# A change to a kernel

A Trainium2 kernel in Tile for eight cores. Each change is traced through the code before it is run; then its result is given, and at the end why.

## The reference

~~~python
import numpy as np
import jax
import jax.numpy as jnp
def _softmax(x, axis=-1):
    return jax.nn.softmax(x, axis=axis)
def _gelu(x):
    return jax.nn.gelu(x, approximate=True)
def _silu(x):
    return jax.nn.silu(x)
def _sigmoid(x):
    return jax.nn.sigmoid(x)
def _layernorm(x, axis=-1, eps=1e-05):
    m = jnp.mean(x, axis=axis, keepdims=True)
    v = jnp.var(x, axis=axis, keepdims=True)
    return (x - m) / jnp.sqrt(v + eps)
def _scatter_add(tgt, idx, src, axis=0):
    return tgt.at[idx].add(src)
def _segment_sum(src, seg, n):
    return jax.ops.segment_sum(src, seg, n)
kernel_name = 'mk_sandwich_d1_jaxref_r4_9d0476'
def setup_float32(seed: int=0):
    np.random.seed(seed)
    _w = jnp.asarray
    def _L0_attn_setup():
        import math
        import jax, jax.numpy as jnp
        import numpy as np
        N_HEAD = 16
        def _reference_tuple_inner(x, W_dq, W_uq, W_dkv, W_uk, W_uv, W_o):
            B, T, C = x.shape
            nh = N_HEAD
            hs = C // nh
            kvl = W_dkv.shape[0]
            k_eff = (W_dq.T @ W_uq.T @ W_uk).reshape(nh, hs, kvl)
            v_eff = (W_uv.T @ W_o.T).reshape(kvl, nh, hs).transpose(1, 0, 2)
            c_kv = x @ W_dkv.T
            q = (x @ W_dq.T @ W_uq.T).reshape(B, T, nh, hs).transpose(0, 2, 1, 3)
            q_lat = jnp.einsum('bhtd,hdl->bhtl', q, k_eff)
            attn = jnp.einsum('bhtl,bsl->bhts', q_lat, c_kv) / math.sqrt(hs)
            causal_mask = jnp.triu(jnp.ones((T, T), bool), k=1)
            attn = jnp.where(causal_mask[None, None], -jnp.inf, attn)
            attn = jax.nn.softmax(attn, axis=-1)
            ctx = jnp.einsum('bhts,bsl->bhtl', attn, c_kv)
            y = jnp.einsum('bhtl,hld->bhtd', ctx, v_eff).transpose(0, 2, 1, 3).reshape(B, T, C)
            return (y, c_kv)
        key = jax.random.key(0)
        ks = jax.random.split(key, 7)
        B, T, C = (4, 512, 256)
        QL, KVL = (64, 64)
        s = 0.02
        return {'x': jax.random.normal(ks[0], (B, T, C), jnp.float32), 'W_dq': jax.random.normal(ks[1], (QL, C), jnp.float32) * s, 'W_uq': jax.random.normal(ks[2], (C, QL), jnp.float32) * s, 'W_dkv': jax.random.normal(ks[3], (KVL, C), jnp.float32) * s, 'W_uk': jax.random.normal(ks[4], (C, KVL), jnp.float32) * s, 'W_uv': jax.random.normal(ks[5], (C, KVL), jnp.float32) * s, 'W_o': jax.random.normal(ks[6], (C, C), jnp.float32) * s}
    _L0_attn_in = _L0_attn_setup()
    def _L0_ffn_setup():
        import jax, jax.numpy as jnp
        import numpy as np
        E, K, D, F = (8, 2, 256, 1024)
        EPS = 1e-06
        B, S = (2, 256)
        key = jax.random.key(0)
        ks = jax.random.split(key, 6)
        s_in = 1.0 / np.sqrt(D)
        s_mid = 1.0 / np.sqrt(F)
        return {'x': jax.random.normal(ks[0], (B, S, D), dtype=jnp.float32), 'Wg': jax.random.normal(ks[1], (D, E), dtype=jnp.float32) * s_in, 'gamma': jnp.ones((E, D), dtype=jnp.float32), 'beta': jnp.zeros((E, D), dtype=jnp.float32), 'W1': jax.random.normal(ks[2], (E, D, F), dtype=jnp.float32) * s_in, 'b1': jnp.zeros((E, F), dtype=jnp.float32), 'W2': jax.random.normal(ks[3], (E, F, D), dtype=jnp.float32) * s_mid, 'b2': jnp.zeros((E, D), dtype=jnp.float32)}
    _L0_ffn_in = _L0_ffn_setup()
    _d = {'L0_attn_x': _L0_attn_in['x'], 'L0_attn_W_dq': _L0_attn_in['W_dq'], 'L0_attn_W_uq': _L0_attn_in['W_uq'], 'L0_attn_W_dkv': _L0_attn_in['W_dkv'], 'L0_attn_W_uk': _L0_attn_in['W_uk'], 'L0_attn_W_uv': _L0_attn_in['W_uv'], 'L0_attn_W_o': _L0_attn_in['W_o'], 'L0_ffn_Wg': _L0_ffn_in['Wg'], 'L0_ffn_gamma': _L0_ffn_in['gamma'], 'L0_ffn_beta': _L0_ffn_in['beta'], 'L0_ffn_W1': _L0_ffn_in['W1'], 'L0_ffn_b1': _L0_ffn_in['b1'], 'L0_ffn_W2': _L0_ffn_in['W2'], 'L0_ffn_b2': _L0_ffn_in['b2']}
    _x0 = _d['L0_attn_x']
    _d['L0_attn_x'] = jax.random.normal(jax.random.fold_in(jax.random.key(0), 1), (4, 1024, 256), dtype=_x0.dtype)
    del _x0
    return _d
def reference_float32(L0_attn_x, L0_attn_W_dq, L0_attn_W_uq, L0_attn_W_dkv, L0_attn_W_uk, L0_attn_W_uv, L0_attn_W_o, L0_ffn_Wg, L0_ffn_gamma, L0_ffn_beta, L0_ffn_W1, L0_ffn_b1, L0_ffn_W2, L0_ffn_b2):
    def _L0_attn_ref(x, W_dq, W_uq, W_dkv, W_uk, W_uv, W_o):
        import math
        import jax, jax.numpy as jnp
        import numpy as np
        N_HEAD = 16
        def _reference_tuple_inner(x, W_dq, W_uq, W_dkv, W_uk, W_uv, W_o):
            B, T, C = x.shape
            nh = N_HEAD
            hs = C // nh
            kvl = W_dkv.shape[0]
            k_eff = (W_dq.T @ W_uq.T @ W_uk).reshape(nh, hs, kvl)
            v_eff = (W_uv.T @ W_o.T).reshape(kvl, nh, hs).transpose(1, 0, 2)
            c_kv = x @ W_dkv.T
            q = (x @ W_dq.T @ W_uq.T).reshape(B, T, nh, hs).transpose(0, 2, 1, 3)
            q_lat = jnp.einsum('bhtd,hdl->bhtl', q, k_eff)
            attn = jnp.einsum('bhtl,bsl->bhts', q_lat, c_kv) / math.sqrt(hs)
            causal_mask = jnp.triu(jnp.ones((T, T), bool), k=1)
            attn = jnp.where(causal_mask[None, None], -jnp.inf, attn)
            attn = jax.nn.softmax(attn, axis=-1)
            ctx = jnp.einsum('bhts,bsl->bhtl', attn, c_kv)
            y = jnp.einsum('bhtl,hld->bhtd', ctx, v_eff).transpose(0, 2, 1, 3).reshape(B, T, C)
            return (y, c_kv)
        return _reference_tuple_inner(x, W_dq, W_uq, W_dkv, W_uk, W_uv, W_o)[0]
    def _L0_ffn_ref(x, Wg, gamma, beta, W1, b1, W2, b2):
        import jax, jax.numpy as jnp
        import numpy as np
        E, K, D, F = (8, 2, 256, 1024)
        EPS = 1e-06
        B, S = (2, 256)
        orig_shape = x.shape
        xf = x.reshape(-1, orig_shape[-1])
        scores = xf @ Wg
        w, idx = jax.lax.top_k(scores, K)
        w = jax.nn.softmax(w, axis=-1)
        mu = jnp.mean(xf, axis=-1, keepdims=True)
        var = jnp.var(xf, axis=-1, keepdims=True)
        xhat = (xf - mu) * jax.lax.rsqrt(var + EPS)
        normed = xhat[None, :, :] * gamma[:, None, :] + beta[:, None, :]
        h = jax.nn.relu(jnp.einsum('end,edf->enf', normed, W1) + b1[:, None, :])
        out = jnp.einsum('enf,efd->end', h, W2) + b2[:, None, :] + xf[None, :, :]
        cw = jnp.sum(w[..., None] * jax.nn.one_hot(idx, E, dtype=w.dtype), axis=1)
        y = jnp.einsum('ne,end->nd', cw, out)
        return y.reshape(orig_shape)
    x = L0_attn_x
    x = x + _layernorm(_L0_attn_ref(_layernorm(x, axis=-1), L0_attn_W_dq, L0_attn_W_uq, L0_attn_W_dkv, L0_attn_W_uk, L0_attn_W_uv, L0_attn_W_o), axis=-1)
    x = x + _layernorm(_L0_ffn_ref(_layernorm(x, axis=-1), L0_ffn_Wg, L0_ffn_gamma, L0_ffn_beta, L0_ffn_W1, L0_ffn_b1, L0_ffn_W2, L0_ffn_b2), axis=-1)
    return x
_drawn_inputs = setup_float32
def setup_float32(seed=0):
    import zlib
    import numpy as np
    out = dict(_drawn_inputs(seed))
    spreads = {'L0_ffn_gamma': (1.0, 0.2),
     'L0_ffn_beta': (0.0, 0.348),
     'L0_ffn_b1': (0.0, 0.338),
     'L0_ffn_b2': (0.0, 0.289)}
    factors = {'L0_attn_W_dq': 8.0, 'L0_attn_W_uq': 8.0, 'L0_attn_W_uk': 8.0}
    for name, (base, spread) in spreads.items():
        noise = np.random.default_rng([zlib.crc32(name.encode()), seed]).standard_normal(out[name].shape)
        drawn = base * np.exp(spread * noise) if base else spread * noise
        out[name] = jnp.asarray(drawn.astype(out[name].dtype))
    for name, factor in factors.items():
        out[name] = (out[name] * factor).astype(out[name].dtype)
    return out
def setup_inputs():
    return {k: jnp.asarray(v).astype(jnp.bfloat16) for k, v in setup_float32(0).items()}
def reference(**inputs):
    out = reference_float32(**{k: v.astype(jnp.float32) for k, v in inputs.items()})
    return jax.tree.map(lambda v: v.astype(jnp.bfloat16), out)
~~~

## The kernel

This version passes the check below.

~~~python
import itertools
import numpy as np
import ml_dtypes
import concourse.bass as bass
from concourse import mybir
F32 = mybir.dt.float32
BF16 = mybir.dt.bfloat16
F16 = mybir.dt.float16
ALU = mybir.AluOpType
ACTF = mybir.ActivationFunctionType
AX = mybir.AxisListType
def input_shard_spec():
    return {"L0_attn_x": (("core_a", "core_b"), None, None)}
def kernel(tc, ins, outs):
    nc = tc.nc
    out = outs[0]
    x = ins["L0_attn_x"]
    NE, D, FF = 8, 256, 1024
    C = 112
    p_idx = np.arange(128)
    blk_np = np.repeat((p_idx[:, None] % 64 // 16 == np.arange(4)[None, :])[:, :, None], 128, axis=2)
    blk_np = blk_np.reshape(128, 512).astype(np.float16)
    dm = np.zeros((2, 128, 128), np.float32)
    for hh in range(2):
        dm[hh] = np.where(p_idx[None, :] <= 2 * (p_idx[:, None] % 64) + hh, 0.0, -60000.0)
    dm_np = dm.astype(np.float16)
    tri_np = (p_idx[:, None] < p_idx[None, :]).astype(np.float32)
    pack_np = np.concatenate(
        [tri_np, np.ones((128, 128)), np.tile(np.arange(1, C + 1)[None, :], (128, 1))],
        axis=1,
    ).astype(ml_dtypes.bfloat16)
    dmq_np = np.zeros((2, 128, 1792), np.float32)
    for hh in range(2):
        dmq_np[hh] = np.where(np.arange(1792)[None, :] - 768 <= 2 * p_idx[:, None] + hh, 0.0, -1e30)
    dmq_d = nc.inline_tensor(dmq_np.astype(ml_dtypes.bfloat16), name="c_dmq")
    pack_d = nc.inline_tensor(pack_np, name="c_pack")
    blk_d = nc.inline_tensor(blk_np, name="c_blk")
    dm_d = nc.inline_tensor(dm_np, name="c_dm")
    half = nc.sync.partition_id() % 2
    half_pe = nc.tensor.partition_id() % 2
    with tc.block(schedule_with_timeline_sim=True):
        with (
            tc.sbuf_pool(name="const", bufs=1) as cp,
            tc.sbuf_pool(name="work", bufs=2) as wp,
            tc.sbuf_pool(name="prob", bufs=3) as pp,
            tc.psum_pool(name="ps_s", bufs=2) as ps_s,
            tc.psum_pool(name="ps_o", bufs=2) as ps_o,
            tc.psum_pool(name="ps_m", bufs=1) as ps_m,
            tc.psum_pool(name="ps_f", bufs=1) as ps_f,
        ):
            x_sb = cp.tile([128, 8, 256], BF16, name="x_sb")
            x_own = cp.tile([128, 4, 256], BF16, name="x_own")
            xv = x[0].rearrange("(t p) c -> p t c", p=128)
            nc.sync.dma_start(out=x_sb[:, 0:2, :], in_=xv[:, 0:2, :])
            wdq = cp.tile([64, 256], BF16, name="wdq")
            wdkv = cp.tile([64, 256], BF16, name="wdkv")
            wuq = cp.tile([128, 2, 64], BF16, name="wuq")
            wuk = cp.tile([128, 2, 64], BF16, name="wuk")
            wuv = cp.tile([128, 2, 64], BF16, name="wuv")
            wo = cp.tile([128, 2, 256], BF16, name="wo")
            ident_t = cp.tile([128, 128], BF16, name="ident")
            ident = ident_t[:]
            pack = cp.tile([128, 256 + C], BF16, name="pack")
            tri = pack[:, 0:128]
            ones = pack[:, 128:256]
            iota1 = pack[:, 256 : 256 + C]
            blk = cp.tile([128, 4, 128], F16, name="blk")
            dmask = cp.tile([128, 128], F16, name="dmask")
            xo = x[0].rearrange("(j p h) c -> h p j c", p=128, h=2)
            nc.sync.dma_start(out=wdkv[:], in_=ins["L0_attn_W_dkv"][:])
            nc.sync.dma_start(out=wdq[:], in_=ins["L0_attn_W_dq"][:])
            nc.sync.dma_start(out=wuq[:], in_=ins["L0_attn_W_uq"][:].rearrange("(a p) l -> p a l", p=128))
            nc.sync.dma_start(out=wuk[:], in_=ins["L0_attn_W_uk"][:].rearrange("(a p) l -> p a l", p=128))
            nc.sync.dma_start(out=blk[:], in_=blk_d[:].rearrange("p (i q) -> p i q", i=4))
            nc.sync.dma_start(out=x_sb[:, 2:4, :], in_=xv[:, 2:4, :])
            nc.sync.dma_start(out=dmask[:], in_=dm_d[bass.ds(half, 1), :, :].squeeze(0))
            nc.sync.dma_start(out=wuv[:], in_=ins["L0_attn_W_uv"][:].rearrange("(a p) l -> p a l", p=128))
            nc.sync.dma_start(out=wo[:], in_=ins["L0_attn_W_o"][:].rearrange("(a p) l -> p a l", p=128))
            nhalf = cp.tile([128, 8], F32, name="nhalf")
            nc.gpsimd.memset(nhalf[:], -0.5)
            warm = cp.tile([128, 1], F32, name="warm")
            nc.scalar.activation(warm[:], nhalf[:, 0:1], ACTF.Exp)
            dcol = cp.tile([128, 128], F32, name="dcol")
            nc.gpsimd.iota(
                dcol[:], pattern=[[1, 128]], base=0, channel_multiplier=-1, allow_small_or_imprecise_dtypes=True
            )
            nc.vector.tensor_scalar(ident, dcol[:], 0.0, None, ALU.is_equal)
            wg = cp.tile([128, 2, 8], BF16, name="wg")
            nc.sync.dma_start(out=wg[:], in_=ins["L0_ffn_Wg"][:].rearrange("(a p) e -> p a e", p=128))
            vecs = cp.tile([128, 128], BF16, name="vecs")
            nc.gpsimd.memset(vecs[:], 0.0)
            nc.sync.dma_start(out=vecs[0:16, :], in_=ins["L0_ffn_gamma"][:].rearrange("e (a p) -> (e a) p", p=128))
            nc.sync.dma_start(out=vecs[16:32, :], in_=ins["L0_ffn_beta"][:].rearrange("e (a p) -> (e a) p", p=128))
            nc.sync.dma_start(out=vecs[32:96, :], in_=ins["L0_ffn_b1"][:].rearrange("e (a p) -> (e a) p", p=128))
            b2 = cp.tile([8, 256], BF16, name="b2")
            nc.sync.dma_start(out=b2[:], in_=ins["L0_ffn_b2"][:])
            nc.sync.dma_start(out=x_sb[:, 4:8, :], in_=xv[:, 4:8, :])
            nc.sync.dma_start(out=x_own[:], in_=xo[bass.ds(half, 1), :, :, :].squeeze(0))
            nc.sync.dma_start(out=pack[:], in_=pack_d[:])
            w1 = cp.tile([128, NE, 2, FF], BF16, name="w1")
            w2 = cp.tile([128, NE, 8, D], BF16, name="w2")
            for e in range(NE):
                nc.sync.dma_start(out=w1[:, e], in_=ins["L0_ffn_W1"][e].rearrange("(a p) f -> p a f", p=128))
                nc.sync.dma_start(out=w2[:, e], in_=ins["L0_ffn_W2"][e].rearrange("(a p) d -> p a d", p=128))
            ident16 = cp.tile([128, 128], F16, name="ident16")
            nc.vector.tensor_scalar(ident16[:], dcol[:], 0.0, None, ALU.is_equal)
            v_aug = cp.tile([128, 8, 16, 17], BF16, name="v_aug")
            nc.gpsimd.memset(v_aug[:, :, :, 16:17], 1.0)
            def rpow(dst, src, eps):
                n = src.shape[-1]
                t = wp.tile([128, 8], F32, name="rp_t")
                nc.vector.tensor_scalar(t[:, 0:n], src, eps, None, ALU.add)
                nc.gpsimd.tensor_tensor(dst, t[:, 0:n], nhalf[:, 0:n], ALU.pow)
            with tc.high_priority(offset=-3000):
                wz = cp.tile([128, 128], BF16, name="wz")
                nc.vector.memset(wz[:], 0.0)
                wu = ps_o.tile([128, 128], F32, name="o")
                for _ in range(100):
                    nc.tensor.matmul(wu[:], lhsT=wz[:], rhs=wz[:], start=True, stop=True)
            wT = cp.tile([128, 2, 128], BF16, name="wT")
            pw = ps_f.tile([128, 2, 128], BF16, tag="f")
            for a in range(2):
                nc.tensor.transpose(pw[:, a, 0:64], wdq[:, a * 128 : (a + 1) * 128], ident[0:64, 0:64])
                nc.tensor.transpose(pw[:, a, 64:128], wdkv[:, a * 128 : (a + 1) * 128], ident[0:64, 0:64])
            nc.scalar.copy(wT[:], pw[:])
            wuqT = cp.tile([64, 2, 128], BF16, name="wuqT")
            pu = ps_m.tile([64, 2, 128], BF16, tag="m")
            for a in range(2):
                nc.tensor.transpose(pu[:, a, :], wuq[:, a, :], ident)
            nc.scalar.copy(wuqT[:], pu[:])
            z16 = cp.tile([64, 64], F16, name="z16")
            pz = ps_f.tile([64, 64], F32, tag="f")
            for a in range(2):
                nc.tensor.matmul(pz[:], lhsT=wuq[:, a, :], rhs=wuk[:, a, :], start=(a == 0), stop=(a == 1))
            nc.scalar.copy(z16[:], pz[:])
            mk = cp.tile([64, 256], F16, name="mk")
            pm = ps_m.tile([64, 256], F32, tag="m")
            nc.tensor.matmul(pm[:], lhsT=z16[:], rhs=wdq[:], start=True, stop=True)
            nc.scalar.copy(mk[:], pm[:])
            woT = cp.tile([128, 2, 256], BF16, name="woT")
            veff = cp.tile([64, 256], F16, name="veff")
            def prep_veff():
                pwo = ps_f.tile([128, 2, 256], BF16, tag="f")
                for a in range(2):
                    for b in range(2):
                        nc.tensor.transpose(pwo[:, a, b * 128 : (b + 1) * 128], wo[:, b, a * 128 : (a + 1) * 128], ident)
                nc.scalar.copy(woT[:], pwo[:])
                pv = ps_m.tile([64, 256], F32, tag="m")
                for a in range(2):
                    nc.tensor.matmul(pv[:], lhsT=wuv[:, a, :], rhs=woT[:, a, :], start=(a == 0), stop=(a == 1))
                nc.scalar.copy(veff[:], pv[:])
            vecT = cp.tile([128, 96], F32, name="vecT")
            gbT = cp.tile([128, 2, 2, 8], F32, name="gbT")
            def prep_vecs():
                pvt = ps_f.tile([128, 128], BF16, tag="f")
                nc.tensor.transpose(pvt[:], vecs[:], ident)
                nc.vector.tensor_copy(vecT[:], pvt[:, 0:96])
                nc.gpsimd.tensor_copy(gbT[:], vecT[:, 0:32].rearrange("p (n e a) -> p n a e", n=2, a=2))
            kT = cp.tile([128, 2, 1024], F16, name="kT")
            qm_all = cp.tile([128, 4, 2, 4, 128], F16, name="qm_all")
            def prep(j):
                on_act = nc.scalar.copy
                on_dve = nc.vector.tensor_copy
                early = on_act if j < 2 else on_dve
                h = wp.tile([128, 2, 256], F16, name="h")
                mv = wp.tile([128, 2, 2], F32, name="mv")
                rs = wp.tile([128, 2], F32, name="rs")
                for u in range(2):
                    st = wp.tile([128, 6], F32, name="st")
                    nc.vector.bn_stats(out=st[:], in_=x_sb[:, 2 * j + u, :])
                    nc.vector.bn_aggr(out=mv[:, u, :], in_=st[:])
                rpow(rs[:], mv[:, :, 1], 1e-5)
                if j == 0:
                    for u in range(2):
                        nc.vector.tensor_scalar(
                            h[:, u, :], x_sb[:, 2 * j + u, :], mv[:, u, 0:1], rs[:, u : u + 1], ALU.subtract, ALU.mult
                        )
                else:
                    nmr = wp.tile([128, 2], F32, name="nmr")
                    nc.vector.scalar_tensor_tensor(nmr[:], mv[:, :, 0], -1.0, rs[:], ALU.mult, ALU.mult)
                    for u in range(2):
                        nc.gpsimd.tensor_scalar(
                            h[:, u, :], x_sb[:, 2 * j + u, :], rs[:, u : u + 1], nmr[:, u : u + 1], ALU.mult, ALU.add
                        )
                ph = ps_f.tile([128, 2, 256], F16, tag="f")
                for u in range(2):
                    for a in range(2):
                        nc.tensor.transpose(
                            ph[:, a, u * 128 : (u + 1) * 128], h[:, u, a * 128 : (a + 1) * 128], ident16[:]
                        )
                hT = wp.tile([128, 2, 256], F16, name="hT")
                if j < 2:
                    on_dve(hT[:, 0], ph[:, 0])
                    on_act(hT[:, 1], ph[:, 1])
                else:
                    on_dve(hT[:], ph[:])
                pc = ps_m.tile([64, 256], F32, tag="m")
                for a in range(2):
                    nc.tensor.matmul(pc[:], lhsT=wT[:, a, 64:128], rhs=hT[:, a, :], start=(a == 0), stop=(a == 1))
                pa = ps_f.tile([64, 128], F32, tag="f")
                for a in range(2):
                    own = hT[:, a, :].rearrange("p (q h) -> p q h", h=2)[:, :, bass.ds(half_pe, 1)]
                    nc.tensor.matmul(
                        pa[:], lhsT=wT[:, a, 0:64], rhs=own.rearrange("p q h -> p (q h)"), start=(a == 0), stop=(a == 1)
                    )
                ca = wp.tile([64, 256], F16, name="ca")
                on_dve(ca[:], pc[:])
                aq = wp.tile([64, 128], F16, name="aq")
                early(aq[:], pa[:])
                pq = ps_m.tile([128, 2, 128], F32, tag="m")
                for g in range(2):
                    nc.tensor.matmul(pq[:, g, :], lhsT=wuqT[:, g, :], rhs=aq[:], start=True, stop=True)
                pk = ps_f.tile([128, 2, 256], F32, tag="f")
                for g in range(2):
                    nc.tensor.matmul(pk[:, g, :], lhsT=mk[:, g * 128 : (g + 1) * 128], rhs=ca[:], start=True, stop=True)
                qT = wp.tile([128, 2, 128], F16, name="qT")
                for g in range(2):
                    on_dve(qT[:, g], pq[:, g])
                early(kT[:, 0, j * 256 : (j + 1) * 256], pk[:, 0, :])
                qm = qm_all[:, j]
                for g in range(2):
                    eng = nc.gpsimd if (j > 0 and g == 1) else nc.vector
                    eng.tensor_tensor(
                        qm[:, g], qT[:, g, :].unsqueeze(1).to_broadcast([128, 4, 128]), blk[:], ALU.mult
                    )
                    if g == 0:
                        early(kT[:, 1, j * 256 : (j + 1) * 256], pk[:, 1, :])
                if j == 0:
                    prep_veff()
                pvv = ps_m.tile([128, 2, 256], F32, tag="m")
                for u in range(2):
                    nc.tensor.matmul(pvv[:, u, :], lhsT=ca[:, u * 128 : (u + 1) * 128], rhs=veff[:], start=True, stop=True)
                on_act(v_aug[:, 2 * j : 2 * j + 2, :, 0:16], pvv[:].rearrange("p u (h d) -> p u h d", d=16))
            pend = [cp.tile([128, 16, 128], BF16, name=f"pend{i}") for i in range(2)]
            def attention(j, hook=None):
                qm = qm_all[:, j]
                o = [ps_o.tile([128, 512], F32, name="o") for _ in range(2)]
                first = [True, True]
                chunks = [(kb, g) for kb in range(2 * j + 1) for g in range(2)] + [(2 * j + 1, None)]
                def scores(kb, g):
                    s = ps_s.tile([128, 2, 512], F32, name="s", offset=0, bufs=2)
                    end = g is None
                    masked = kb >= 2 * j
                    rows = [slice(0, 64), slice(64, 128)]
                    keys = slice(kb * 128, (kb + 1) * 128)
                    for gg in range(2) if end else (g,):
                        for r in range(2):
                            nc.tensor.matmul(
                                s[:, r, gg * 256 : (gg + 1) * 256] if end else s[:, r, :],
                                lhsT=kT[rows[r], gg, keys],
                                rhs=qm[rows[r], gg, :, 64:128] if end else qm[rows[r], gg, :, :],
                                start=(gg == 0 or not end),
                                stop=not masked,
                                skip_group_check=end,
                            )
                    if masked:
                        for r in range(2):
                            nh = 8 if end else 4
                            nc.tensor.matmul(
                                s[:, r, :].rearrange("p (i q) -> p i q", i=nh)[:, :, 0:64],
                                lhsT=dmask[rows[r], :],
                                rhs=ident16[rows[r], rows[r]].unsqueeze(1).to_broadcast([64, nh, 64]),
                                start=False,
                                stop=True,
                                skip_group_check=end,
                            )
                    if not end:
                        p = pp.tile([128, 8, 128], BF16, name="p")
                        nc.scalar.activation(
                            p[:], s[:].rearrange("p a (i q) -> p (a i) q", q=128), ACTF.Exp, scale=0.25
                        )
                    else:
                        p = pend[j % 2]
                        nc.scalar.activation(
                            p[:, :, 64:128], s[:].rearrange("p a (i q) -> p (a i) q", q=64), ACTF.Exp, scale=0.25
                        )
                    return p
                def pvmm(kb, g, p, last):
                    if g is None:
                        heads = [8 * gg + 4 * r + i for r in range(2) for gg in range(2) for i in range(4)]
                    else:
                        heads = range(8 * g, 8 * g + 8)
                    for n, hd in enumerate(heads):
                        for r in range(2):
                            nc.tensor.matmul(
                                o[r][:, 17 * hd : 17 * hd + 17],
                                lhsT=p[64 * r : 64 * r + 64, n, :],
                                rhs=v_aug[64 * r : 64 * r + 64, kb, hd, :],
                                start=first[r],
                                stop=last,
                                skip_group_check=True,
                            )
                            first[r] = False
                prev = None
                for c in chunks:
                    p = scores(*c)
                    if prev is not None:
                        pvmm(*prev, False)
                    if hook is not None:
                        hook()
                    prev = (*c, p)
                pvmm(*prev, True)
                return o
            x1 = cp.tile([128, 4, 256], F32, name="x1")
            xf = cp.tile([128, 4, 256], F32, name="xf")
            xh = cp.tile([128, 4, 256], F16, name="xh")
            cw16 = cp.tile([128, 4, 8], F16, name="cw16")
            mask = cp.tile([128, 4, 8], BF16, name="mask")
            oh = cp.tile([128, 4, NE, C], BF16, name="oh")
            iota8 = cp.tile([128, 8], F32, name="iota8")
            nc.gpsimd.iota(iota8[:], pattern=[[1, 8]], base=0, channel_multiplier=0, allow_small_or_imprecise_dtypes=True)
            rl_all = cp.tile([128, 4, 16], F32, name="rl_all")
            pos_all = cp.tile([128, 4, 8], BF16, name="pos_all")
            ehalf = cp.tile([128, 3], F32, name="ehalf")
            nc.gpsimd.memset(ehalf[:, 0:2], -0.5)
            nc.gpsimd.memset(ehalf[:, 2:3], 0.5)
            etile = cp.tile([128, 1], F32, name="etile")
            nc.gpsimd.memset(etile[:], float(np.e))
            def at(t, j):
                return t[:, j] if isinstance(j, int) else t[:, bass.ds(j, 1)].squeeze(1)
            def post(j, o, fb=None):
                x1j, xoj = at(x1, j), at(x_own, j)
                if fb is None:
                    rl, xfj, xhj, cwj = rl_all[:, j, :], xf[:, j, :], xh[:, j, :], cw16[:, j, :]
                else:
                    rl, xfj, xhj, cwj = fb
                if fb is None:
                    os_t = wp.tile([128, 16, 17], F32, name="os", bufs=1)
                    o1 = wp.tile([128, 272], F32, name="o1", bufs=1)
                    nc.scalar.copy(o1[:], o[1][:, 0:272])
                    nc.vector.tensor_tensor(os_t[:].rearrange("p h d -> p (h d)"), o[0][:, 0:272], o1[:], ALU.add)
                    o = os_t
                nc.vector.reciprocal(rl, o[:, :, 16])
                y = wp.tile([128, 16, 16], F32, name="y")
                nc.vector.tensor_tensor(y[:], o[:, :, 0:16], rl.unsqueeze(2).to_broadcast([128, 16, 16]), ALU.mult)
                yf = y[:].rearrange("p h d -> p (h d)")
                st = wp.tile([128, 6], F32, name="st2")
                mv = wp.tile([128, 2], F32, name="mv2")
                rs = wp.tile([128, 1], F32, name="rs2")
                nc.vector.bn_stats(out=st[:], in_=yf)
                nc.vector.bn_aggr(out=mv[:], in_=st[:])
                rpow(rs[:], mv[:, 1:2], 1e-5)
                nc.vector.scalar_tensor_tensor(x1j, yf, rs[:, 0:1], xoj, ALU.mult, ALU.add)
                nsh = wp.tile([128, 1], F32, name="nsh")
                nc.vector.scalar_tensor_tensor(nsh[:], mv[:, 0:1], -1.0, rs[:], ALU.mult, ALU.mult)
                st1 = wp.tile([128, 6], F32, name="st3")
                mv1 = wp.tile([128, 2], F32, name="mv3")
                nc.vector.bn_stats(out=st1[:], in_=x1j)
                nc.vector.bn_aggr(out=mv1[:], in_=st1[:])
                vv = wp.tile([128, 3], F32, name="vv")
                pw3 = wp.tile([128, 3], F32, name="pw3")
                nc.vector.tensor_scalar(
                    vv[:, 1:3], mv1[:, 1:2].to_broadcast([128, 2]), 1.0 + 1e-6, 1e-11, ALU.mult, ALU.add
                )
                nc.vector.tensor_scalar(vv[:, 0:1], mv1[:, 1:2], 1e-5, None, ALU.add)
                nc.gpsimd.tensor_tensor(pw3[:], vv[:], ehalf[:], ALU.pow)
                r1 = pw3[:, 0:1]
                nc.vector.tensor_scalar(xhj, x1j, mv1[:, 0:1], pw3[:, 1:2], ALU.subtract, ALU.mult)
                rinv = wp.tile([128, 1], F32, name="rinv")
                nc.vector.tensor_tensor(rinv[:], r1, pw3[:, 2:3], ALU.mult)
                nmr = wp.tile([128, 1], F32, name="nmr1")
                nc.vector.scalar_tensor_tensor(nmr[:], mv1[:, 0:1], -1.0, r1, ALU.mult, ALU.mult)
                nc.gpsimd.tensor_scalar(xfj, x1j, r1, nmr[:, 0:1], ALU.mult, ALU.add)
                nc.gpsimd.tensor_scalar(x1j, x1j, 1.0, nsh[:, 0:1], ALU.mult, ALU.add)
                px = ps_m.tile([128, 2, 128], F16, tag="m")
                for a in range(2):
                    nc.tensor.transpose(px[:, a, :], xhj[:, a * 128 : (a + 1) * 128], ident16[:])
                xhT = wp.tile([128, 2, 128], F16, name="xhT")
                nc.vector.tensor_copy(xhT[:], px[:])
                pg = ps_m.tile([128, 8], F32, tag="m")
                for a in range(2):
                    nc.tensor.matmul(pg[:], lhsT=xhT[:, a, :], rhs=wg[:, a, :], start=(a == 0), stop=(a == 1))
                top = wp.tile([128, 8], F32, name="top")
                nc.vector.max(out=top[:], in_=pg[:])
                ix = wp.tile([128, 8], mybir.dt.uint32, name="ix")
                nc.vector.max_index(out=ix[:], in_max=top[:], in_values=pg[:])
                ixf = wp.tile([128, 2], F32, name="ixf")
                nc.vector.tensor_copy(ixf[:], ix[:, 0:2])
                m1 = wp.tile([128, 8], F32, name="m1")
                nc.vector.tensor_scalar(m1[:], iota8[:], ixf[:, 0:1], None, ALU.is_equal)
                if fb is None:
                    msk = mask[:, j, :]
                else:
                    msk_t = wp.tile([128, 8], BF16, name="msk_fb")
                    msk = msk_t[:]
                nc.vector.scalar_tensor_tensor(msk, iota8[:], ixf[:, 1:2], m1[:], ALU.is_equal, ALU.add)
                def weights():
                    dlt = wp.tile([128, 1], F32, name="dlt")
                    nc.vector.tensor_scalar(dlt[:], top[:, 1:2], top[:, 0:1], rinv[:, 0:1], ALU.subtract, ALU.mult)
                    ex = wp.tile([128, 1], F32, name="ex")
                    nc.gpsimd.tensor_tensor(ex[:], etile[:], dlt[:], ALU.pow)
                    wts = wp.tile([128, 2], F32, name="wts")
                    nc.vector.tensor_scalar(wts[:, 1:2], ex[:], 1.0, None, ALU.add)
                    nc.vector.reciprocal(wts[:, 0:1], wts[:, 1:2])
                    nc.vector.tensor_tensor(wts[:, 1:2], ex[:], wts[:, 0:1], ALU.mult)
                    m2 = wp.tile([128, 8], F32, name="m2")
                    nc.vector.tensor_scalar(m2[:], iota8[:], ixf[:, 1:2], wts[:, 1:2], ALU.is_equal, ALU.mult)
                    nc.vector.scalar_tensor_tensor(cwj, m1[:], wts[:, 0:1], m2[:], ALU.mult, ALU.add)
                if fb is not None:
                    weights()
                    return
                pr = ps_m.tile([128, 8], F32, tag="m")
                nc.tensor.matmul(pr[:], lhsT=tri, rhs=mask[:, j, :], start=True, stop=(j % 2 == 0))
                if j % 2 == 1:
                    nc.tensor.matmul(pr[:], lhsT=ones, rhs=mask[:, j - 1, :], start=False, stop=True)
                pos = pos_all[:, j, :]
                nc.vector.scalar_tensor_tensor(pos, pr[:], 1.0, mask[:, j, :], ALU.add, ALU.mult)
                for n in range(2):
                    nc.vector.tensor_tensor(
                        oh[:, j, 4 * n : 4 * n + 4],
                        iota1.unsqueeze(1).to_broadcast([128, 4, C]),
                        pos[:, 4 * n : 4 * n + 4].unsqueeze(2).to_broadcast([128, 4, C]),
                        ALU.is_equal,
                    )
                weights()
            acc = cp.tile([128, 4, 256], F32, name="acc")
            outb = cp.tile([128, 4, 256], BF16, name="outb")
            def ffn(j0, late):
                tiles = (j0, j0 + 1)
                def fm(n, shape, dt):
                    if late and n:
                        return ps_m.tile(shape, dt, name="late", tag="m")
                    return ps_f.tile(shape, dt, name="early", tag="f")
                def evac_copy(dst, src):
                    if late:
                        nc.scalar.copy(dst, src)
                    else:
                        nc.vector.tensor_copy(dst, src)
                xn = wp.tile([128, 2, NE, C], BF16, name="xn", bufs=1)
                for hf in range(2):
                    for a in range(2):
                        px = fm(a, [128, 4, C], F32)
                        for n, j in enumerate(tiles):
                            nc.tensor.matmul(
                                px[:],
                                lhsT=xh[:, j, a * 128 : (a + 1) * 128],
                                rhs=oh[:, j, 4 * hf : 4 * hf + 4, :],
                                start=(n == 0),
                                stop=(n == 1),
                            )
                        if late and hf == 0 and a == 1:
                            for i in range(4):
                                e = 4 * hf + i
                                ga = vecT[:, 2 * e + a : 2 * e + a + 1]
                                be = vecT[:, 16 + 2 * e + a : 17 + 2 * e + a]
                                nc.scalar.activation(xn[:, a, e, :], px[:, i, :], ACTF.Identity, bias=be, scale=ga)
                        else:
                            gb = [
                                gbT[:, n, a, 4 * hf : 4 * hf + 4].unsqueeze(2).to_broadcast([128, 4, C])
                                for n in range(2)
                            ]
                            xg = wp.tile([128, 4, C], F32, name="xg")
                            nc.vector.tensor_tensor(xg[:], px[:], gb[0], ALU.mult)
                            nc.gpsimd.tensor_tensor(xn[:, a, 4 * hf : 4 * hf + 4, :], xg[:], gb[1], ALU.add)
                        yield
                oht = wp.tile([128, 2, NE, 128], BF16, name="oht", bufs=2)
                cwT = wp.tile([8, 2, 128], F16, name="cwT")
                pws = ps_f.tile([128, 8], F32, tag="f")
                for e in range(NE):
                    for n, j in enumerate(tiles):
                        nc.tensor.matmul(
                            pws[0:C, e : e + 1], lhsT=oh[:, j, e, :], rhs=cw16[:, j, e : e + 1], start=(n == 0), stop=(n == 1)
                        )
                wsl = wp.tile([128, 8], F32, name="wsl")
                nc.vector.tensor_copy(wsl[0:C, :], pws[0:C, :])
                for n, j in enumerate(tiles):
                    pt = fm(n, [128, NE, 128], BF16)
                    for e in range(NE):
                        nc.tensor.transpose(pt[0:C, e, :], oh[:, j, e, :], ident)
                    evac_copy(oht[0:C, n], pt[0:C])
                    pct = fm(1 - n, [8, 128], F16)
                    nc.tensor.transpose(pct[:], cw16[:, j, :], ident16[:])
                    evac_copy(cwT[:, n, :], pct[:])
                    yield
                eo = wp.tile([128, NE, 256], BF16, name="eo", bufs=2)
                if late:
                    late_tiles.extend((xn, wsl, cwT, eo))
                def mm1(e):
                    hT = wp.tile([128, 8, C], BF16, name="hT_ffn", bufs=3)
                    for hf in range(2):
                        pht = ps_s.tile([128, 4, C], F32, name="h", offset=0, bufs=4)
                        ph = pht[:]
                        for i in range(4):
                            f = 4 * hf + i
                            for a in range(2):
                                nc.tensor.matmul(
                                    ph[:, i, :],
                                    lhsT=w1[:, e, a, f * 128 : (f + 1) * 128],
                                    rhs=xn[:, a, e, :],
                                    start=(a == 0),
                                    stop=(a == 1),
                                )
                        if hf == 0:
                            b1h = vecT[:, 32 + 8 * e : 36 + 8 * e].unsqueeze(2).to_broadcast([128, 4, C])
                            nc.vector.tensor_tensor(hT[:, 0:4, :], ph, b1h, ALU.add)
                            nc.vector.tensor_scalar(hT[:, 0:4, :], hT[:, 0:4, :], 0.0, None, ALU.max)
                        else:
                            for i in range(4):
                                f = 4 + i
                                b1c = vecT[:, 32 + 8 * e + f : 33 + 8 * e + f]
                                nc.scalar.activation(hT[:, f, :], ph[:, i, :], ACTF.Relu, bias=b1c)
                    return hT
                def mm2(e, hT):
                    po = ps_o.tile([128, 256], F32, name="o")
                    for f in range(8):
                        nc.tensor.matmul(
                            po[0:C, :], lhsT=hT[:, f, :], rhs=w2[:, e, f, :], start=(f == 0), stop=(f == 7)
                        )
                    nc.scalar.activation(eo[0:C, e, :], po[0:C, :], ACTF.Copy, scale=wsl[0:C, e : e + 1])
                hT = mm1(0)
                for e in range(NE):
                    nxt = mm1(e + 1) if e + 1 < NE else None
                    yield
                    mm2(e, hT)
                    hT = nxt
                    yield
                for n, j in enumerate(tiles):
                    py = (ps_f if n == 0 else ps_m).tile([128, 256], F32, tag="f" if n == 0 else "m")
                    nc.tensor.matmul(py[:], lhsT=cwT[:, n, :], rhs=b2[:], start=True, stop=False)
                    for e in range(NE):
                        nc.tensor.matmul(
                            py[:], lhsT=oht[0:C, n, e, :], rhs=eo[0:C, e, :], start=False, stop=(e == NE - 1)
                        )
                    nc.vector.tensor_tensor(acc[:, j, :], py[:], xf[:, j, :], ALU.add)
                    yield
            LO, HI = 2.0**-100, 2.0**110
            flag = cp.tile([128, 1], mybir.dt.int32, name="flag")
            late_tiles = []
            def guard():
                ok = wp.tile([128, 96], BF16, name="ok", bufs=1)
                t = wp.tile([128, 64], F32, name="ok_t", bufs=1)
                rl = rl_all[:].rearrange("p j h -> p (j h)")
                nc.vector.tensor_scalar(t[:], rl, 1.0 / HI, None, ALU.is_ge)
                nc.vector.scalar_tensor_tensor(ok[:, 0:64], rl, 1.0 / LO, t[:], ALU.is_le, ALU.mult)
                nc.vector.tensor_scalar(
                    ok[:, 64:96], pos_all[:].rearrange("p j e -> p (j e)"), float(C), None, ALU.is_le
                )
                red = wp.tile([128, 1], BF16, name="ok_red", bufs=1)
                nc.vector.tensor_reduce(red[:], ok[:], AX.X, ALU.min)
                pf = ps_m.tile([128, 1], F32, tag="m")
                nc.tensor.matmul(pf[:], lhsT=ones, rhs=red[:], start=True, stop=True)
                nc.vector.tensor_scalar(flag[:], pf[:], 127.5, None, ALU.is_lt)
                return nc.values_load(flag[0:1, 0:1], min_val=0, max_val=1)
            def fallback():
                dmq = oh[:, 0:2].rearrange("p j e c -> p (j e c)")
                nc.sync.dma_start(out=dmq, in_=dmq_d[bass.ds(half, 1), :, :].squeeze(0))
                sm = x_sb[:].rearrange("p t c -> p (t c)").bitcast(F32)
                p = pend[1][:].rearrange("p a b -> p (a b)")[:, 0:1024]
                hTf = pend[0][:].rearrange("p (f b) c -> p f (b c)", b=2)[:, :, 0:128]
                qz = wp.tile([128, 2, 128], F16, name="qz", bufs=1)
                nc.vector.memset(qz[:], 0.0)
                qf = qm_all[:].rearrange("p j g i q -> p (j g i) q")
                oS = wp.tile([128, 16, 17], F32, name="oS", bufs=1)
                with tc.For_i(0, 4, 1) as j:
                    with tc.For_i(0, 2, 1) as g, tc.For_i(0, 4, 1) as i:
                        for r in range(2):
                            rows = slice(64 * r, 64 * r + 64)
                            hd = g * 8 + i + 4 * r
                            nc.vector.tensor_copy(
                                qz[rows, r, :], qf[rows, bass.ds(j * 8 + g * 4 + i, 1), :].squeeze(1)
                            )
                            s = ps_s.tile([128, 1024], F32, name="s", offset=0, bufs=2)
                            for c0 in (0, 512):
                                nc.tensor.matmul(
                                    s[:, c0 : c0 + 512],
                                    lhsT=qz[:, r, :],
                                    rhs=kT[:, bass.ds(g, 1), c0 : c0 + 512].squeeze(1),
                                    start=True,
                                    stop=True,
                                )
                            nc.vector.tensor_tensor(sm, s[:], dmq[:, bass.ds(768 - j * 256, 1024)], ALU.add)
                            mx = wp.tile([128, 1], F32, name="mx_fb")
                            nc.vector.tensor_reduce(mx[:], sm, AX.X, ALU.max)
                            nmx = wp.tile([128, 1], F32, name="nmx_fb")
                            nc.vector.tensor_scalar(nmx[:], mx[:], -0.25, None, ALU.mult)
                            nc.scalar.activation(p, sm, ACTF.Exp, bias=nmx[:, 0:1], scale=0.25)
                            ppt = ps_f.tile([128, 8, 128], BF16, tag="f")
                            for b in range(8):
                                nc.tensor.transpose(ppt[:, b, :], p[:, b * 128 : (b + 1) * 128], ident)
                            pT = pp.tile([128, 8, 128], BF16, name="p")
                            nc.vector.tensor_copy(pT[:], ppt[:])
                            oh_ps = ps_m.tile([128, 17], F32, tag="m")
                            for b in range(8):
                                nc.tensor.matmul(
                                    oh_ps[:],
                                    lhsT=pT[:, b, :],
                                    rhs=v_aug[:, b, bass.ds(hd, 1), :].squeeze(1),
                                    start=(b == 0),
                                    stop=(b == 7),
                                )
                            nc.vector.tensor_copy(oS[:, bass.ds(hd, 1), :].squeeze(1), oh_ps[:])
                    rl = wp.tile([128, 16], F32, name="rl_fb")
                    xff = wp.tile([128, 256], F32, name="fin")
                    xhf = wp.tile([128, 256], F16, name="xh_fb")
                    cwb = wp.tile([128, 8], F16, name="cw_fb")
                    post(j, oS, (rl[:], xff[:], xhf[:], cwb[:]))
                    cwf = wp.tile([128, 8], F32, name="cwf_fb", bufs=1)
                    nc.vector.tensor_copy(cwf[:], cwb[:])
                    pct = ps_m.tile([8, 128], F16, tag="m")
                    nc.tensor.transpose(pct[:], cwb[:], ident16[:])
                    ct = wp.tile([8, 128], F16, name="ct_fb")
                    nc.vector.tensor_copy(ct[:], pct[:])
                    py = ps_f.tile([128, 256], F32, tag="f")
                    nc.tensor.matmul(py[:], lhsT=ct[:], rhs=b2[:], start=True, stop=True)
                    nc.vector.tensor_tensor(at(acc, j), py[:], xff[:], ALU.add)
                    px = ps_m.tile([128, 2, 128], F16, tag="m")
                    for a in range(2):
                        nc.tensor.transpose(px[:, a, :], xhf[:, a * 128 : (a + 1) * 128], ident16[:])
                    xhT = wp.tile([128, 2, 128], F16, name="xhT")
                    nc.vector.tensor_copy(xhT[:], px[:])
                    with tc.For_i(0, NE, 1) as e:
                        xnf = wp.tile([128, 2, 128], BF16, name="xnf")
                        for a in range(2):
                            ga = vecT[:, bass.ds(2 * e + a, 1)]
                            be = vecT[:, bass.ds(16 + 2 * e + a, 1)]
                            nc.vector.tensor_scalar(xnf[:, a, :], xhT[:, a, :], ga, be, ALU.mult, ALU.add)
                        w1e = w1[:].rearrange("p e a f -> p (e a) f")
                        w2e = w2[:].rearrange("p e f d -> p (e f) d")
                        for f in range(8):
                            ph = ps_f.tile([128, 128], F32, tag="f")
                            for a in range(2):
                                nc.tensor.matmul(
                                    ph[:],
                                    lhsT=w1e[:, bass.ds(2 * e + a, 1), f * 128 : (f + 1) * 128].squeeze(1),
                                    rhs=xnf[:, a, :],
                                    start=(a == 0),
                                    stop=(a == 1),
                                )
                            nc.vector.tensor_scalar(
                                hTf[:, f, :], ph[:], vecT[:, bass.ds(32 + 8 * e + f, 1)], 0.0, ALU.add, ALU.max
                            )
                        po = ps_f.tile([128, 256], F32, tag="f")
                        for f in range(8):
                            nc.tensor.matmul(
                                po[:],
                                lhsT=hTf[:, f, :],
                                rhs=w2e[:, bass.ds(8 * e + f, 1), :].squeeze(1),
                                start=(f == 0),
                                stop=(f == 7),
                            )
                        nc.vector.scalar_tensor_tensor(
                            at(acc, j), po[:], cwf[:, bass.ds(e, 1)], at(acc, j), ALU.mult, ALU.add
                        )
                nc.vector.tensor_copy(xf[:, 2:4, :], acc[:, 2:4, :])
                for t in late_tiles:
                    nc.vector.memset(t[:], 0.0)
            def final(j):
                st = wp.tile([128, 6], F32, name="st4")
                mv = wp.tile([128, 2], F32, name="mv4")
                rs = wp.tile([128, 1], F32, name="rs4")
                nc.vector.bn_stats(out=st[:], in_=acc[:, j, :])
                nc.vector.bn_aggr(out=mv[:], in_=st[:])
                rpow(rs[:], mv[:, 1:2], 1e-5)
                t = wp.tile([128, 256], F32, name="fin")
                nc.vector.tensor_scalar(t[:], acc[:, j, :], mv[:, 0:1], None, ALU.subtract)
                nc.vector.scalar_tensor_tensor(outb[:, j, :], t[:], rs[:, 0:1], x1[:, j, :], ALU.mult, ALU.add)
            every = [cp.tile([128, 8, 256], BF16, name=f"every{j}") for j in range(4)]
            def exchange(cc, j):
                cc.remote_dma_broadcast_einops(
                    every[j][:], outb[:, j, :], remote_sem=cc.sems[j], repeat="R p f -> S p R f"
                )
                cc.wait_inc(cc.sems[j], 16, acquire=[every[j][:]])
                eng = nc.sync if j % 2 == 0 else nc.scalar
                eng.dma_start(
                    out=out.rearrange("b (j p h) c -> j p b (h c)", p=128, h=2)[j],
                    in_=every[j][:].rearrange("p (b h) c -> p b (h c)", h=2),
                )
            prep(0)
            for t in pend:
                nc.gpsimd.memset(t[:, :, 0:64], 0.0)
            prep(1)
            o = attention(0)
            prep(2)
            prep(3)
            post(0, o)
            o = attention(1)
            prep_vecs()
            post(1, o)
            o2 = attention(2)
            post(2, o2)
            o3 = attention(3)
            with tc.high_priority():
                post(3, o3)
                bad = guard()
            early, late = ffn(0, False), ffn(2, True)
            for _ in range(22):
                next(early)
            for _ in range(11):
                next(late)
            for _ in early:
                pass
            with tc.If(bad):
                fallback()
            with tc.collective(replica_groups=[list(range(8))], shared_outs=[t[:] for t in every], sems=4) as cc:
                final(0)
                exchange(cc, 0)
                final(1)
                exchange(cc, 1)
                for _ in range(12):
                    next(late)
                final(2)
                exchange(cc, 2)
                for _ in late:
                    pass
                final(3)
                exchange(cc, 3)
~~~

## The check

Each version is built for the chip and then run in the instruction-level simulator with its race detector on. The run must end, and the outputs must be finite and agree with the reference within bounds. A version can fail by a data race, a semaphore race, a deadlock, NaN or inf, wrong values, a read of memory that it has not written, or a refusal by the build. The simulator fills memory that was never written with NaN and refuses most reads of bytes that still belong to an earlier tile. Tile gives a tile its slot at its first write; tiles of one tag take their slots in the order in which the code first writes them, while other ready work may be reordered; a deadlock over slots is found when the kernel is built. The race detector takes semaphore waits and drains, with what follows from them, as order. Queue order serves between TensorE's matmuls and transposes, except in the row-tile case below; on another engine it does not order a compute instruction's write after an earlier compute instruction's read, whatever the distance. It also counts as data races, when nothing orders them, two engines on one PSUM bank and 32-partition quadrant, reads included; two matmuls from different row tiles of one tiling mode into one bank and quadrant; and two Pool instructions in which different Q7 cores both read or both write the same 16 partitions, the cores being counted from each operand's start partition. A wait on an engine's compute instruction covers its earlier compute instructions. Most reads of SBUF or PSUM bytes last written under another tensor's name are refused, padding included.

## Change 1, to the kernel above

~~~diff
--- before.py
+++ after.py
@@ -112,11 +112,11 @@
                 nc.vector.tensor_scalar(t[:, 0:n], src, eps, None, ALU.add)
                 nc.gpsimd.tensor_tensor(dst, t[:, 0:n], nhalf[:, 0:n], ALU.pow)
             with tc.high_priority(offset=-3000):
-                wz = cp.tile([128, 128], BF16, name="wz")
+                wz = cp.tile([128, 240], BF16, name="wz")
                 nc.vector.memset(wz[:], 0.0)
                 wu = ps_o.tile([128, 128], F32, name="o")
                 for _ in range(100):
-                    nc.tensor.matmul(wu[:], lhsT=wz[:], rhs=wz[:], start=True, stop=True)
+                    nc.tensor.matmul(wu[:], lhsT=wz[:, 0:128], rhs=wz[:, 0:128], start=True, stop=True)
             wT = cp.tile([128, 2, 128], BF16, name="wT")
             pw = ps_f.tile([128, 2, 128], BF16, tag="f")
             for a in range(2):
@@ -232,7 +232,7 @@
                     nc.tensor.matmul(pvv[:, u, :], lhsT=ca[:, u * 128 : (u + 1) * 128], rhs=veff[:], start=True, stop=True)
                 on_act(v_aug[:, 2 * j : 2 * j + 2, :, 0:16], pvv[:].rearrange("p u (h d) -> p u h d", d=16))
             pend = [cp.tile([128, 16, 128], BF16, name=f"pend{i}") for i in range(2)]
-            def attention(j, hook=None):
+            def attention(j):
                 qm = qm_all[:, j]
                 o = [ps_o.tile([128, 512], F32, name="o") for _ in range(2)]
                 first = [True, True]
@@ -296,8 +296,10 @@
                     p = scores(*c)
                     if prev is not None:
                         pvmm(*prev, False)
-                    if hook is not None:
-                        hook()
+                    for r in range(2):
+                        nc.tensor.matmul(
+                            o[r][:, 272:512], lhsT=wz[:, 0:128], rhs=wz[:], start=True, stop=True, skip_group_check=True
+                        )
                     prev = (*c, p)
                 pvmm(*prev, True)
                 return o
~~~

### Trace

1. Hunks, in order.
 - Hunk 1: `wz` (pool `cp`, bufs=1) widens from 128 to 240 BF16 columns, 224 bytes more per partition. The 100 warm-up matmuls now read `wz[:, 0:128]`.
 - Hunk 2: `attention` loses its `hook` parameter.
 - Hunk 3: the hook call becomes two matmuls per chunk into `o[r][:, 272:512]` (PSUM tag "o", one bank per r), `start=True`, operands from `wz`.

2. Hunk 1: is every byte of `wz` written before use? `nc.vector.memset(wz[:], 0.0)` covers all 240 columns under the same name. The warm-up shapes remain [128,128]. Growth is small; on a rough guess, not summed over the other tiles, the large tiles (`w1` and `w2` 64 KiB together, `every` 16 KiB) leave tens of KiB. Closed.

3. Hunk 2: does a caller pass a hook? The calls are `attention(0)` to `attention(3)`, with no second argument. Closed.

4. Hunk 3, legality. Output is 128 partitions by 240 fp32 columns, 272..511 of a 512-column bank. lhsT is [128,128], rhs [128,240], both BF16 in SBUF. No bank boundary is crossed, and `post` reads only `o[r][:, 0:272]`, so the zeros are never read. `skip_group_check=True` mirrors the neighbouring matmuls. Legal.

5. Race? The new matmul uses all 128 rows, while `pvmm` uses 64-row tiles, so these are not two row tiles of one tiling mode, and the columns are disjoint. TensorE queue order serves between them. `o[0]` and `o[1]` have two slots of tag "o", as before. No race found.

6. What does `start=True` do to the same bank's sums? The Trainium skill, on PSUM, states that a `first_mm` matmul clears the written-bits of the whole 2 KiB bank on every quadrant it writes, whichever columns it writes, and that a later matmul without it overwrites where the bit is clear. Here M=128, so all four quadrants of bank `o[r]` lose their bits, columns 0..271 included.

7. First trips, j=0. Chunks are (0,0), (0,1), (1,None).
 - Trip 0: scores; no `pvmm`; dummy clears an empty bank, harmless.
 - Trip 1: `pvmm(0,0)`: its first matmul per r has start=True, then `first[r] = False`; heads 0..7 are written. Dummy clears all their bits.
 - Trip 2: `pvmm(0,1)` with start=False writes heads 8..15, which have not been summed before. Dummy clears again.
 - After the loop: `pvmm(1,None)` with start=False over all 16 heads finds clear bits and overwrites every sum.
 A middle trip for j=3 is the same: chunk (3,0) replaces what (2,0) left. Only the final chunk survives.

8. Could the dummies move ahead of the first `pvmm` and be harmless? The language's bank rule gives two TensorE instructions on one bank of one tensor queue order, and the existing accumulation (one start=True, other heads relying on cleared bits) needs that order too. The dummies stay between the chunks.

9. What does the final chunk hold? `p = pend[j % 2]`; the Exp writes only `p[:, :, 64:128]`, and columns 0:64 are zero from `nc.gpsimd.memset(t[:, :, 0:64], 0.0)`. So output partitions 0..63 of both `o[0]` and `o[1]` become exactly 0, including the denominator column 16 of every head. `os_t` is 0 there, `nc.vector.reciprocal(rl, o[:, :, 16])` gives inf, and `y` = 0·inf = NaN. This reaches `x1`, `xh` and the router.

10. Does `guard` rescue it? `rl` being inf fails `is_le` 1/LO, so `flag` is 1 and `fallback` recomputes attention, `x1`, `acc` and `xf[:, 2:4]`, and zeroes `xn`, `wsl`, `cwT`, `eo`. But the late generator was advanced 11 times: four yields for `xn`, two for `oht`, then mm1(0),(1); mm2(0); mm1(2); mm2(1); mm1(3). The `hT` of experts 2 and 3 are already computed from NaN `xn` (a matmul over tokens spreads NaN to every slot column, 0·NaN included), and `hT` is not in `late_tiles`. After the fallback, mm2(2) gives NaN `po`, times zero `wsl` still NaN, into `eo`, `py` and `acc[:, 2:4]`. Whether the Relu keeps a NaN the Trainium skill does not say, but the inf and NaN of step 9 precede it regardless.

11. Weighing: space, shapes, races and slots closed. The certain fault is the bank-wide clearing of written-bits, which discards all but the last chunk and leaves zero denominators for half the queries. Non-finite values appear first at the reciprocal in `post(0, o)`, ahead of any finite mismatch. A clean rescue by the fallback is the smaller possibility. The forecast is inf or NaN.

Verdict before the run: it produces NaN or inf (chance of passing: 4 in 100).

### Result

The version produced NaN or inf.

~~~text
concourse.bass_interp.WorkerFailure: Worker process crashed during simulation: 1 (exit code 1), 2 (exit code 1), 3 (exit code 1), 4 (exit code 1), 5 (exit code 1), 6 (exit code 1), 7 (exit code 1), 8 (exit code 1)
Worker 1 raised bass_rust.NonfiniteError: rl_all_323 has 16384 nonfinite elements, 50%
(The other workers' errors are in this exception's `raised`, and on stderr.)
~~~

## Trying a fix

Steps 6, 7 and 9 found this fault. The message's 50% fits partitions 0..63, where `nc.vector.reciprocal` met zero denominators. Both `r` banks need `start=True` only before their first `pvmm`.

~~~diff
--- before.py
+++ after.py
@@ -299,5 +299,5 @@
                     for r in range(2):
                         nc.tensor.matmul(
-                            o[r][:, 272:512], lhsT=wz[:, 0:128], rhs=wz[:], start=True, stop=True, skip_group_check=True
+                            o[r][:, 272:512], lhsT=wz[:, 0:128], rhs=wz[:], start=first[r], stop=True, skip_group_check=True
                         )
                     prev = (*c, p)
~~~

`first[r]` is True only in trip 0, before any sum exists, so those dummies write fresh zeros. The first `pvmm` then clears the bank; the next dummy overwrites columns 272..511 and later ones add zero, leaving columns 0..271 alone. No space or slot changes. The remaining risk is a bank race between 64-row `pvmm` and 128-row dummies that the inf hid; their tiling modes differ, so it weighs little. Chance of passing: 88 in 100.

The patched version passed the check.

The pass confirms that clearing the bits between chunks was the fault; it was not run on a chip. The patch cures it, adds no order and gives up no filler matmul. The pass does not show that `fallback` works. No other place shows the slip.

## Why change 1 failed

The rule comes from the Trainium skill on PSUM: a `first_mm` matmul clears the written-bits of the whole 2 KiB bank on the quadrants it writes. Before the change `first[r]` let just one matmul per bank do so, ahead of every sum.

The clearing is real on trn2, but `guard` sees inf fail `is_le`, sets the flag, and `fallback` recomputes. Whether NaN in the in-flight `hT` survives Relu is not settled. No run on a chip is shown, so whether its final output would be wrong stays open; the fault reported is the non-finite `rl_all` in the simulator.

The trace in hindsight. Step 6 decided it, with steps 7 and 9 carrying it to the zero denominators. The patched version keeps `start=True` in trip 0 and passes, which bears out step 7's "harmless" there, and it agrees with step 8's reliance on queue order.

The message settles that `rl_all` holds the non-finite values and in what share. Half fits partitions 0..63, and step 11 names `post(0, o)` as the place where they appear first.

Step 2's room of "tens of KiB" was an estimate; the patched version keeps the wider `wz`, so it fits. Step 10's "NaN `po`" rests on a guess about Relu and max with NaN, as it half admits. The patched version keeps those fallback lines; no message shows that path run.

To carry over. When a filler matmul is added into unused columns of a PSUM bank that holds an open accumulation, check its `start` flag: on trn2 `start=True` clears the written-bits of the whole bank on the quadrants written, whichever columns it names.
